# A change to a kernel

A Trainium2 kernel in raw Bass. Each change is traced through the code before it is run; then its result is given, and at the end why.

## The inputs

The reference program's inputs, by name, type and shape:

~~~text
x: float32 [1, 128, 256]
ctx_768: float32 [1, 12544, 192]
L0_xattn_Wq: float32 [256, 256]
L0_xattn_bq: float32 [256]
L0_xattn_Wk: float32 [192, 256]
L0_xattn_bk: float32 [256]
L0_xattn_Wv: float32 [192, 256]
L0_xattn_bv: float32 [256]
L0_xattn_W1: float32 [256, 512]
L0_xattn_b1: float32 [512]
L0_xattn_W2: float32 [512, 256]
L0_xattn_b2: float32 [256]
L0_attn_c_attn_w: float32 [256, 768]
L0_attn_c_attn_b: float32 [768]
L0_attn_c_proj_w: float32 [256, 256]
L0_attn_c_proj_b: float32 [256]
L0_ffn_Wg: float32 [256, 8]
L0_ffn_bg: float32 [8]
L0_ffn_W1: float32 [8, 256, 1024]
L0_ffn_b1: float32 [8, 1024]
L0_ffn_W2: float32 [8, 1024, 256]
L0_ffn_b2: float32 [8, 256]
L1_xattn_Wq: float32 [256, 1024]
L1_xattn_Wk: float32 [192, 1024]
L1_xattn_Wv: float32 [192, 1024]
L1_xattn_Wo: float32 [1024, 256]
L1_xattn_bo: float32 [256]
L1_attn_W: float32 [256, 256]
L1_ffn_router_kernel_DE: float32 [256, 8]
L1_ffn_kernel_gating_EDF: float32 [8, 256, 512]
L1_ffn_kernel_up_EDF: float32 [8, 256, 512]
L1_ffn_kernel_down_EFD: float32 [8, 512, 256]
~~~

## The kernel

This version passes the check below. Parts that the changes do not touch are left out, as marked.

~~~python
from contextlib import ExitStack
import numpy as np
import concourse.bass as bass
from concourse import mybir
F32 = mybir.dt.float32
F16 = mybir.dt.float16
ALU = mybir.AluOpType
ACT = mybir.ActivationFunctionType
AX = mybir.AxisListType
P = 128
EPS = 1e-5
H = 16
VS = 32.0
# ... lines 14 to 17 left out
        self.engine, self.sem, self.n = engine, sem, 0
# ... lines 19 to 22 left out
def bc(ap, axis, shape):
    return ap.unsqueeze(axis).to_broadcast(shape)
def by_rows(region, a, n):
    return region[:, 0:a * n].rearrange("p (a n) -> p a n", a=a)
def perceiver_kernel(nc, d, out):
    _, N_TOK, D = d["x"].shape
    _, M, C = d["ctx_768"].shape
# ... lines 30 to 33 left out
    NT = M // P
# ... lines 35 to 40 left out
    CLEN = CH * P
    assert CLEN == MAXB * MAXC
    CB = C - P
    NF, NF1 = F0 // P, F1 // P
    with ExitStack() as ctx:
        def sb(name, shape, dt):
            return ctx.enter_context(nc.sbuf_tensor(name, shape, dt))
        def sem(name):
            return ctx.enter_context(nc.semaphore(name))
# ... lines 50 to 68 left out
        W = sb("W", [P, 15680], F32)
# ... lines 70 to 73 left out
        att = sb("att", [P, 1024], F32)
        ident = sb("ident", [P, P], F32)
# ... lines 76 to 78 left out
        by16 = sb("by16", [P, H], F32)
# ... lines 80 to 83 left out
        ps = ctx.enter_context(nc.psum_tensor("ps", [P, 8, 512], F32))
# ... lines 85 to 88 left out
        def dram(name, shape, dt=F16):
            return nc.dram_tensor(name, shape, dt, kind="Internal").ap()
# ... lines 91 to 109 left out
        constants, rows_blank, keys_const = sem("constants"), sem("rows_blank"), sem("keys_const")
# ... lines 111 to 119 left out
        max_scored, max_reduced, max_copied, max_merged, maxima_made, shift_made, shift_turned, rows_made = (
            sem(n) for n in ("max_scored", "max_reduced", "max_copied", "max_merged", "maxima_made", "shift_made",
                             "shift_turned", "rows_made"))
        late_scored, late_reduced = sem("late_scored"), sem("late_reduced")
        keys_summed, keys_hi, keys_low = (sem(n) for n in ("keys_summed", "keys_hi", "keys_low"))
# ... lines 125 to 131 stand in the diff
        low_placed = sem("low_placed")
        outT_made, outT_turned = sem("outT_made"), sem("outT_turned")
        tail_blank, cp_blank = sem("tail_blank"), sem("cp_blank")
        sa_centred, sa_exped, sa_turned, sa_copied = (
# ... lines 136 to 153 left out
        def row_select(name):
            return ident[0:8, BR[name]:BR[name] + 1].to_broadcast([8, P])
        class XA:
            pass
        L0, L1 = XA(), XA()
        L0.n, L0.dh, L0.hp, L0.inner = 0, 16, 8, 256
        L0.wq, L0.wk, L0.wv = W[:, 0:512], W[:, 512:1024], W[:, 1024:1536]
        L0.wk16 = wv16[:, :, 256:512]
        L0.wv_low = wv16[:, 3, 0:256], wv16[:, 3, 512:768]
        L0.running = W[:, 5568:7360].bitcast(F16).rearrange("p (h k) -> p h k", h=H // 4)
        L0.k_parts = [W[:, 9152 + 448 * n:9152 + 448 * (n + 1)].bitcast(F16) for n in range(6)]
        L0.copied = [p16_flat[:, n * CLEN:(n + 1) * CLEN] for n in range(3)]
        L0.dram = dram("keys0_hi", (256, M)), dram("keys0_low", (256, M))
        L0.apart, L0.shift_rows = 4, slice(96, 128)
        L1.n, L1.dh, L1.hp, L1.inner = 1, 64, 2, 1024
        L1.wq, L1.wk = stage[:, 0:2048], stage[:, 2048:4096]
        L1.wv, L1.wo = stage[:, 0:2048], stage[:, 2048:4096]
        L1.wv_low = wv16[:, 3, :], q_max[:, 0:1024]
        L1.wk16 = spare.rearrange("p (a n) -> p a n", a=4)
        L1.running = W[:, 8960:14336].bitcast(F16).rearrange("p (h k) -> p h k", h=H // 2)
        L1.k_parts = ([p16_flat[:, n * CLEN:(n + 1) * CLEN] for n in range(4)]
                      + [W[:, 14784 + 448 * n:14784 + 448 * (n + 1)].bitcast(F16) for n in range(2)])
        L1.copied = [r.bitcast(F16) for r in (att[:, 0:672], W[:, 7168:7840], W[:, 7840:8512])]
        L1.dram = dram("keys1_hi", (1024, M)), dram("keys1_low", (1024, M))
        L1.apart, L1.shift_rows = 1, slice(64, 96)
        L0.merge_after, L1.merge_after = 2, 1
        L0.low_after, L1.low_after = 1, 2
        for L in (L0, L1):
            L.nI = L.inner // P
            L.nB = NCH * L.nI
        L0.k0, L1.k0 = 0, L0.nB
        L0.ng, L1.ng = 1, 2
        for L in (L0, L1):
# ... lines 187 to 190 left out
        SECOND_SHIFT = 8
        L0.gw, L1.gw = 256, 512
        L1.vw, L1.per_bank = 2 * L1.dh + 2, 3
# ... lines 194 to 208 left out
        shift_hi, shift_pair = small[:, 176:184].bitcast(F16), small[:, 144:176]
# ... lines 210 to 239 left out
        TURNS = (turns_of0(), turns_of1())
# ... lines 241 to 258 left out
        for L in (L0, L1):
# ... lines 260 to 277 left out
        def part_stores(L, c, g=0):
            last = L.k0 + L.place[c, (g + 1) * (L.nI // L.ng) - 1]
            return [16 * ((last - n) // 3 + 1) for n in range(3)]
        def turn_left(L, i):
# ... lines 282 to 292 left out
            if is_direct(L, h):
                left = [(max_reduced, N_RED[L.n, n, h])]
                return left + [(max_copied, N_COP[L.n, n, h - L.apart])] if L is L1 else left
            return [(max_copied, N_COP[L.n, n, h])]
        KW0_HOMES = stage[:, 0:3584], W[:, 1536:5120]
        KW0 = [r[:, 1792 * k:1792 * (k + 1)].bitcast(F16).rearrange("p (s k) -> p s k", s=4)
               for r in KW0_HOMES for k in range(2)]
        p_whole = [r[:, 1024 * k:1024 * (k + 1)] for r in (p16_flat.bitcast(F32), W[:, 5568:7616]) for k in range(2)]
        VW0, G0 = L0.dh + 1, H // 2
# ... lines 302 to 305 left out
        v_in = [W[:, 11840 + n * VROW:11840 + (n + 1) * VROW] for n in range(3)]
        values_dram = dram("values0", (NCH, P, 2, VROW), F32)
        O0_BANK, T0_BANK = 6, 7
        PAIRS0 = NT // 2
        assert NT % 2 == 0
        late_keys = [W[:, CLEN // 2 * n:CLEN // 2 * (n + 1)].bitcast(F16) for n in range(3)]
        late_parts = W[:, 5120:5120 + G0 * 2 * NCH].rearrange("p (h c) -> p h c", h=G0)
# ... lines 313 to 323 left out
        def bank0(g, t):
            return t % 2 * 2 if g == 0 else t % 3 * 2
        def scored0(n):
            return n // NCH * NT + (n % NCH + 1) * CH
# ... lines 328 to 339 stand in the diff
        def p_split(part, b, j):
            o = (2 * part + b) * 1024 + j * 512
            return p16_flat[:, o:o + 512]
        E0_STAGE = stage[:, 0:2048], stage[:, 2048:4096]
        E0_VALUES = W[:, 11200:13248], W[:, 13248:15296]
        E0_KEYS = W[:, 0:2048], W[:, 2048:4096]
        E0_PROBS = W[:, 4096:6144], p16_flat.bitcast(F32)
        EXPERT0 = 2 * (E0_STAGE, E0_VALUES, E0_KEYS, E0_PROBS)
        F1W = 2 * F1
        def raw1(e, n):
            if e < 6:
                return (ctxT_a_hi, ctxT_a_lo, ctxT_b)[n][:, 2 * F1W * e:2 * F1W * (e + 1)].bitcast(F32)
            return W[:, F1W * (3 * (e - 6) + n):F1W * (3 * (e - 6) + n + 1)]
# ... lines 353 to 365 left out
        wa, wr = by_rows(W[:, 14336:14848], 2, D), by_rows(W[:, 14848:14864], 2, NE)
# ... lines 367 to 372 left out
        v_tok = att[:, 512:512 + D + 16]
# ... lines 374 to 396 left out
        def sync(sp):
            def load_blocks(s, region, src):
                a, n = src.shape[0] // P, src.shape[1]
                sp.dma_start(by_rows(region, a, n), src.rearrange("(a p) n -> p a n", p=P)).then_inc(s, 16)
            def load_split(s, region, src):
                n = src.shape[1]
                sp.dma_start(region[:, 0:n], src[0:P, :]).then_inc(s, 16)
                sp.dma_start(region[0:CB, n:2 * n], src[P:C, :]).then_inc(s, 16)
# ... lines 405 to 410 left out
            def store_keys(L, b):
                c, i = L.blocks[b]
                n = L.k0 + b
                rows, ks = slice(i * P, (i + 1) * P), slice(c * CLEN, (c + 1) * CLEN)
                sp.wait_ge(keys_hi, n + 1)
                sp.dma_start(L.dram[0][rows, ks], k_part(L, b, 0)).then_inc(st_hi[n % 3], 16)
                sp.wait_ge(keys_low, n + 1)
                sp.dma_start(L.dram[1][rows, ks], k_part(L, b, 1)).then_inc(st_low[n % 3], 16)
# ... lines 419 to 439 left out
            def load_values0(n):
# ... lines 441 to 443 left out
                if n >= 3:
                    sp.wait_ge(weighed, weighed0(n - 3))
                sp.dma_start(v_in[n % 3], values_dram[c, :, g, :]).then_inc(ld_val[n % 3], 16)
            def load_keys1(n):
                g, c = n // NCH, n % NCH
                wait_stores(L1, c, g)
                if n >= 2:
                    sp.wait_ge(scored, n_scored1((n - 2) // NCH, ((n - 2) % NCH + 1) * CH - 1, 1))
# ... lines 452 to 454 left out
                ks, rows = slice(c * CLEN, (c + 1) * CLEN), slice(g * 512, (g + 1) * 512)
# ... lines 456 to 521 left out
            sp.wait_ge(scored, 2 * NT)
            load_expert0(0)
            load_expert0(2)
            sp.wait_ge(weighed, NT)
# ... lines 526 to 555 left out
            for n in range(2, 2 * NCH):
                load_keys1(n)
                for e, u in LOADS1.get(n - NCH, ()):
                    sp.wait_ge(values_summed, NT + chunks_used(e) * CH)
                    load_part1(e, u)
            sp.wait_ge(scored, n_scored1(1, (NCH - 1) * CH - 1, 1))
# ... lines 562 to 564 left out
            sp.wait_ge(values_summed, 2 * NT)
# ... lines 566 to 570 left out
        def gpsimd(pool):
# ... lines 572 to 613 left out
            pool.tensor_scalar(bk_scaled, cols[:, bk:bk + 2], VS, None, ALU.mult).then_inc(bk_made, 1)
            pool.wait_ge(bk_made, 1)
            for g in range(2):
                pool.wait_ge(q_hi, g + 1)
                pool.tensor_tensor(q_two[:, g * 1024:(g + 1) * 1024].rearrange("p (h q) -> p h q", h=8),
                                   bc(q_rest[:, g, :], 1, [P, 8, P]), bc(head16[:, :], 2, [P, 8, P]),
                                   ALU.mult).then_inc(q_low, 1)
                pool.wait_ge(q_low, g + 1)
            hi, low, stack = (t.rearrange("p (g s n) -> p g s n", g=2, s=4) for t in (q_max, q_two, q_one))
            for i in range(4):
                rows = slice(32 * i, 32 * (i + 1))
# ... lines 625 to 668 left out
            for j in range(2):
                rows = slice(64 * j, 64 * (j + 1))
# ... lines 671 to 701 left out
        def tensor(pe):
            def mm(out_, lhsT, rhs, start, stop, **kw):
                return pe.matmul(out_, lhsT, rhs, start=start, stop=stop, **kw)
# ... lines 705 to 707 left out
            def turn_xn(k, bank):
                pe.wait_ge(ln_xn, k + 1)
                pe.transpose(ps[:, bank, 0:P], xn[:, 0:P], ident[:, :])
                pe.transpose(ps[:, bank, P:2 * P], xn[:, P:2 * P], ident[:, :]).then_inc(ln_turned, 1)
            def project_q(L):
                wq = by_rows(L.wq, 2, L.inner)
                pe.wait_ge(ld_w, PROJ_IN[L.n])
                pe.wait_ge(ln_made, 1 if L is L0 else 4)
# ... lines 716 to 738 left out
            def project_keys(L, b, slot):
# ... lines 740 to 754 left out
                for n, (k0, k1) in enumerate(banks):
                    rows = slice(n * CB, (n + 1) * CB)
# ... lines 757 to 774 left out
            def score_pair(L, c, h, slots):
                b = L.place[c, h // L.hp]
                pe.wait_ge(keys_hi, L.k0 + b + 1)
                for n in range(MAXB):
                    for j in range(2):
                        rows, hj = slice(64 * j, 64 * (j + 1)), h + j * L.apart
# ... lines 781 to 784 left out
            def first_pass(L):
                for i, (kind, n, h) in enumerate(TURNS[L.n]):
# ... lines 787 to 789 left out
                    if slot == 3 and BEFORE[L.n][i] is None:
                        pe.wait_ge(q_low, 4) if L is L1 else pe.wait_ge(q_hi, 2)
# ... lines 792 to 795 left out
                    elif kind == "keys":
                        if L is L0 and n == 0:
                            pe.wait_ge(ld_bias, COLS_IN)
                            pe.transpose(ps[:, 3, 0:P], col_in, ident[:, :]).then_inc(cols_turned, 1)
# ... lines 800 to 802 left out
                    elif is_direct(L, h):
                        if n == 0:
                            pe.wait_ge(q_hi, h // L.hp + 1 if L is L0 else 4)
                        if L is L1 and i == len(TURNS[1]) - 1:
                            pe.wait_ge(shift_made, 3)
                            pe.wait_ge(keys_low, L.k0 + L.nB - 1)
                            mm(ps[L.shift_rows, 0, 0:P], shift_pair, ident[:, :], True, True).then_inc(shift_turned, 1)
                        score_pair(L, n, h - L.apart, PAIR[L.n][i - 1:i + 1])
                if L is L0:
                    run_on(T0_BANK, 20)
                    pe.wait_ge(shift_made, 1)
                    pe.wait_ge(values0_out, 4 * NCH)
                    mm(ps[L.shift_rows, O0_BANK, 0:P], shift_pair, ident[:, :], True, True).then_inc(shift_turned, 1)
            def score0(g, t):
                i, n = g * NT + t, g * NCH + t // CH
                bank = bank0(g, t)
                if g and t == 2:
                    pe.wait_ge(late_reduced, len(LATE))
                elif i >= 2:
                    pe.wait_ge(exped, i - 1 if g == 0 or t < 2 else i - 2)
# ... lines 823 to 829 left out
            def weigh0(g, t):
                i, n = g * NT + t, g * NCH + t // CH
                pe.wait_ge(exped, i + 1)
# ... lines 833 to 841 left out
                if t % 2:
                    ins.then_inc(weighed, 1)
# ... lines 844 to 851 left out
            def attend0():
# ... lines 853 to 869 left out
                pe.wait_ge(shift_made, 2)
                mm(ps[L0.shift_rows, T0_BANK, 0:P], shift_pair, ident[:, :], True, True).then_inc(shift_turned, 1)
# ... lines 872 to 880 left out
                for k in range(4):
                    ins = pe.transpose(ps[:, T0_BANK, k * P:(k + 1) * P], att[:, 512 + k * P:512 + (k + 1) * P],
                                       ident[:, :])
                ins.then_inc(outT_turned, 1)
            def score1(g, t, j):
                i, n = (g * NT + t) * 2 + j, g * NCH + t // CH
                if i >= 3:
                    pe.wait_ge(low_made, i - 2)
# ... lines 889 to 896 left out
                    qs = slice((8 * g + hh) * P, (8 * g + hh + 1) * P)
                    o = s_bank(i)[:, k * P:(k + 1) * P]
                    mm(o, both[:, hh, own], q_one[:, qs], True, False)
                    ins = mm(o, hi[:, hh, own], q_two[:, qs], False, True)
# ... lines 901 to 917 stand in the diff
                    ins = mm(o[:, 0:L1.dh + 2], p_split(1, b, h // 4)[:, hh], v4[:, h, 0:L1.dh + 2], False,
                             t == NT - 1, **kw)
                ins.then_inc(weighed, 1)
            def attend1():
# ... lines 922 to 925 left out
                for i in range(2 * NT + 1):
                    g, t = i // NT, i % NT
                    if i < 2 * NT:
                        if i == 1:
                            pe.wait_ge(max_copied, len(N_COP))
                        if i >= 2:
# ... lines 932 to 947 stand in the diff
                    else:
                        pe.wait_ge(att_made, 2)
                        for k in range(4):
                            ins = pe.transpose(ps[:, 3, k * P:(k + 1) * P], att[:, k * P:(k + 1) * P], ident[:, :])
                        ins.then_inc(wo_turned, 1)
                    if i:
                        weigh1((i - 1) // NT, (i - 1) % NT)
            pe.wait_ge(constants, 1)
            turn_xn(0, 6)
            project_q(L0)
            pe.wait_ge(ident16_made, 1)
# ... lines 959 to 962 left out
            for i in range(2):
                ins = pe.transpose(ps[:, 0, i * P:(i + 1) * P], att[:, i * P:(i + 1) * P], ident[:, :])
            ins.then_inc(step_pe, 1)
            def add_causal(r):
                mm(ps[:, 4 + r, :], ident[:, :], bc(causal[:, :], 1, [P, 4, P]), True, False, skip_group_check=True)
# ... lines 968 to 986 left out
            for bank, first in ((1, 0), (3, 2)):
# ... lines 988 to 997 left out
            for a in range(2):
                for j in range(2):
                    for r in range(4):
                        rows, n = slice(32 * r, 32 * (r + 1)), 2 * a + j
                        ins = mm(ps[:, 4 + r, n * P:(n + 1) * P], q_half[rows, j, a, :], kT[rows, a, :], False, True,
                                 skip_group_check=True)
# ... lines 1004 to 1065 left out
            for e in range(NE + 1):
                if e < NE:
                    hidden0(e)
                if e == 0:
                    pe.wait_ge(gate_made, 1)
                    pe.transpose(ps[0:8, 0, 0:P], g_w, ident[:, :]).then_inc(step_pe, 1)
# ... lines 1072 to 1086 left out
            for n, parts in enumerate(((4,), (5, 6), (7,))):
                pe.wait_ge(att_parts, n + 1)
# ... lines 1089 to 1111 left out
            pe.transpose(ps[:, 2, 0:P], mask, ident[:, :]).then_inc(step_pe, 1)
            pe.wait_ge(step_dve, D_KEPT)
            pe.transpose(ps[:, 5, 0:P], prob, ident[:, :]).then_inc(step_pe, 1)
# ... lines 1115 to 1169 left out
        def scalar(act):
            def exp(out_, in_, scale=1.0):
                return act.activation(out_, in_, ACT.Exp, scale=scale)
            def copy_xnT(k, bank):
                act.wait_ge(ln_turned, k + 1)
                act.copy(xnT[:, :, :], ps[:, bank, 0:2 * P].rearrange("p (a b) -> p a b", a=2)).then_inc(ln_made, 1)
# ... lines 1176 to 1181 left out
            def keys_out(L, b, slot):
# ... lines 1183 to 1193 left out
                else:
                    ins = act.copy(dst, src)
                ins.then_inc(keys_hi, 1)
            def copy_maxima(L, c, h, slot):
                banks = 2 if L is L0 else 3
                src = ps[:, 2 * slot:2 * slot + banks, 0:MAXC]
                act.wait_ge(max_scored, n_max(L, c, h if L is L0 else h + 1))
# ... lines 1201 to 1206 left out
                act.copy(dst.rearrange("p (n k) -> p n k", n=banks), src).then_inc(max_copied, 1)
            def values0_copy(c, u, slot):
                a, b = VPARTS[u]
                src = ps[:, 2 * slot, :].rearrange("p (g h c) -> p g h c", g=2, c=L0.dh)
# ... lines 1211 to 1214 left out
                act.copy(dst[:, :, :, 0:L0.dh], src[:, :, 0:(b - a) * G0, :]).then_inc(values0_out, 1)
            def first_pass(L):
                for i, (kind, n, h) in enumerate(TURNS[L.n]):
                    if kind == "ab":
# ... lines 1219 to 1221 left out
                        act.copy(ctxT_a_hi[:, n * CLEN:(n + 1) * CLEN],
                                 ps[:, i % 4 * 2, :].bitcast(F16)[:, 0:CLEN]).then_inc(hi_out, 1)
                    elif kind == "keys":
                        if L is L0 and n == 0:
                            act.wait_ge(cols_turned, 1)
                            act.copy(cols[:, :], ps[:, 3, 0:P]).then_inc(cols_made, 1)
                            act.wait_ge(bk_made, 1)
                        keys_out(L, n, PAIR[L.n][i])
# ... lines 1230 to 1235 stand in the diff
            def attend0():
                first_pass(L0)
                load_exp_table()
                for g in range(2):
                    for t in range(NT):
                        i, bank = g * NT + t, bank0(g, t)
                        act.wait_ge(scored, i + 1)
                        if i >= 4:
                            act.wait_ge(weighed, i // 2 - 1)
                        exp(p_whole[i % 4].rearrange("p (b k) -> p b k", b=2), ps[:, bank:bank + 2, :],
# ... lines 1246 to 1259 stand in the diff
                            act.copy(v_tile(i)[:, :, 0:L1.dh],
                                     v_bank(i).rearrange("p (h c) -> p h c", h=8)).then_inc(values_hi_act, 1)
                        for j in range(2):
                            bank = s_bank(2 * i + j)
                            act.wait_ge(scored, n_scored1(g, t, j))
                            if i >= 2:
# ... lines 1266 to 1271 stand in the diff
                if second:
                    act.wait_ge(gate_pr, 3)
                    exp(g_pr, g_pr).then_inc(gate_exped, 1)
            copy_xnT(0, 6)
# ... lines 1276 to 1285 left out
            act.copy(v_tok[:, 0:D], ps[:, 2, 0:D]).then_inc(step_act, 1)
            for r in range(4):
# ... lines 1288 to 1290 left out
                if r:
                    act.wait_ge(sa_turned, r)
                    act.copy(sa_probT[:, 4 * (r - 1):4 * r, :].rearrange("p n q -> p (n q)"), ps[:, r - 1, :]).then_inc(sa_copied, 1)
            act.wait_ge(sa_turned, 4)
            act.copy(sa_probT[:, 12:16, :].rearrange("p n q -> p (n q)"), ps[:, 3, :]).then_inc(sa_copied, 1)
# ... lines 1296 to 1315 left out
            for e in range(NE):
                gelu0(e)
                if e == 0:
                    act.wait_ge(step_pe, PE_WT)
                    act.copy(wT, ps[0:8, 0, 0:P]).then_inc(step_act, 1)
# ... lines 1321 to 1327 left out
            act.activation(L1.wk16[CB:P, 2, :], wk_b, ACT.Copy, scale=VS).then_inc(wk_scaled, 1)
# ... lines 1329 to 1333 left out
            for j in range(2):
                rows = slice(64 * j, 64 * (j + 1))
                act.activation(by_head[rows, :, :, j, :], q4[rows], ACT.Copy, scale=0.125).then_inc(q_hi, 1)
            attend1()
            for n, (a, b, bank) in enumerate(((0, 4, 3), (4, 7, 0), (7, 8, 1))):
                act.wait_ge(wo_turned, n + 1)
                act.copy(attT1[:, a:b, :], ps[:, bank, 0:(b - a) * P].rearrange("p (a q) -> p a q", q=P)).then_inc(wo_in, 1)
            act.wait_ge(step_pe, PE_WROWS)
            act.copy(w_rows, ps[:, 7, 0:D]).then_inc(step_act, 1)
# ... lines 1343 to 1346 left out
            act.copy(kept_maskT[:, P:2 * P], ps[:, 2, 0:P]).then_inc(step_act, 1)
            act.wait_ge(step_pe, PE_KEPT)
            act.copy(kept_maskT[:, 0:P], ps[:, 5, 0:P]).then_inc(step_act, 1)
# ... lines 1350 to 1358 left out
        def vector(dve):
            settle = Settle(dve, dve_own)
            def ts(out_, a, s1, s2, op0, op1=None):
                if op1 is None:
                    return dve.tensor_scalar(out_, a, s1, None, op0)
                return dve.tensor_scalar(out_, a, s1, s2, op0, op1)
            def tt(out_, a, b, op):
                return dve.tensor_tensor(out_, a, b, op)
            def layernorm(k):
# ... lines 1368 to 1370 left out
                ts(rstd, mv[:, 1:2], EPS, None, ALU.add).then_inc(ln_var, 1)
                dve.wait_ge(ln_rstd, k + 1)
                ts(xn[:, :], x[:, :], mv[:, 0:1], rstd, ALU.subtract, ALU.mult).then_inc(ln_xn, 1)
            def residual(bank, value, n):
                dve.wait_ge(step_pe, value)
                tt(x[:, :], ps[:, bank, 0:D], x[:, :], ALU.add).then_inc(x_made, 1)
                dve.wait_ge(x_made, n)
            def split_chunk(c):
# ... lines 1379 to 1381 left out
                tt(ctx16[c % 4][:, :, C:2 * C], whole, ctx16[c % 4][:, :, 0:C], ALU.subtract).then_inc(ctx_split, 1)
            def keys_low_out(L, b, slot):
# ... lines 1384 to 1389 left out
                if L is L0:
                    i = b % L.nI
                    ins = dve.scalar_tensor_tensor(out=low, in0=src, scalar=bk_scaled[:, i:i + 1], in1=hi,
                                                   op0=ALU.add, op1=ALU.subtract)
                else:
                    ins = tt(low, src, hi, ALU.subtract)
                ins.then_inc(keys_low, 1)
            def merge(L, c, h):
# ... lines 1398 to 1402 left out
                tt(own, own, L.copied[m % 3], ALU.max).then_inc(max_merged, 1)
            def first_pass(L):
                turns, first_maxima = TURNS[L.n], maxima1(0)
                for i in range(len(turns) + 2):
# ... lines 1407 to 1413 left out
                    elif kind == "lo":
                        dve.wait_ge(lo_turned, n + 1)
                        dve.tensor_copy(ctxT_a_lo[:, n * CLEN:(n + 1) * CLEN],
                                        ps[:, i % 4 * 2, :].bitcast(F16)[:, 0:CLEN]).then_inc(lo_out, 1)
                        if n == 0:
# ... lines 1419 to 1425 stand in the diff
                            ins = dve.tensor_reduce(mpart[:, among(L, h), n:n + 1], ps[:, 2 * pair:2 * pair + 2, 0:MAXC],
                                                    AX.XY, ALU.max)
                        else:
                            ins = dve.tensor_reduce(mpart[:, h // 2, n:n + 1], ps[:, 2 * pair + 1, 0:MAXC], AX.X, ALU.max)
# ... lines 1430 to 1432 left out
                    if 0 <= i - L.merge_after < len(turns):
# ... lines 1434 to 1436 left out
                        if L is L1 and kind == "max" and is_direct(L, h) and L.place[n, h // L.hp] > GB1 + 2:
                            next(first_maxima, None)
                if L is L0:
# ... lines 1440 to 1442 left out
                    for _ in range(4):
                        w //= 2
                        settle(tt(L.running[:, :, 0:w], L.running[:, :, 0:w], L.running[:, :, w:2 * w], ALU.max))
# ... lines 1446 to 1450 left out
            def shift0(g):
                own = slice(G0 * g, G0 * (g + 1))
                mx, hi16 = mx_all[:, own], shift_hi[:, own]
                settle(ts(mx, mx, -1.0 / VS, EXP_SHIFT, ALU.mult, ALU.add))
                settle(dve.tensor_copy(hi16, mx))
                dve.tensor_copy(shift_pair[:, own], hi16)
                tt(shift_pair[:, H + G0 * g:H + G0 * (g + 1)], mx, hi16, ALU.subtract).then_inc(shift_made, 1)
            def place_shift0(g, bank):
                rows, heads = L0.shift_rows, slice(G0 * g, G0 * (g + 1))
                dve.wait_ge(shift_turned, g + 1)
                dve.wait_ge(rows_blank, 1)
                tt(q_one[rows, g * 1024:(g + 1) * 1024].rearrange("p (h q) -> p h q", h=8),
                   bc(ps[rows, bank, 0:P], 1, [32, 8, P]), bc(by16[rows, heads], 2, [32, 8, P]),
                   ALU.mult).then_inc(rows_made, 1)
# ... lines 1465 to 1475 left out
            def maxima1(g):
                pairs, own = slice(4 * g, 4 * (g + 1)), slice(8 * g, 8 * (g + 1))
                last, mx, hi16 = small[:, 376 + 4 * g:380 + 4 * g], mx_all[:, own], shift_hi[:, own]
                running = L1.running[:, pairs, :]
                of_group = [key for key in N_COP if key[0] == 1 and key[2] // 8 == g]
                dve.wait_ge(max_merged, max(N_MRG[key] for key in of_group if key in N_MRG))
                dve.wait_ge(max_reduced, max(N_RED[1, c, h + 1] for _, c, h in of_group))
                settle(tt(running[:, :, 0:MAXC], running[:, :, 0:MAXC], running[:, :, MAXC:2 * MAXC], ALU.max))
                yield
                heads = running.rearrange("p u (n k) -> p u n k", n=3)[:, :, 0:3:2, :]
                w = MAXC
                for _ in range(3):
                    w //= 2
                    settle(tt(heads[:, :, :, 0:w], heads[:, :, :, 0:w], heads[:, :, :, w:2 * w], ALU.max))
                    yield
                dve.tensor_reduce(last, mpart[:, pairs, :], AX.X, ALU.max)
                dve.tensor_reduce(mx.rearrange("p (u j) -> p u j", j=2), heads[:, :, :, 0:w], AX.X,
                                  ALU.max).then_inc(maxima_made, 1)
                dve.wait_ge(maxima_made, 3 + g)
                yield
                reduced = mx.rearrange("p (u j) -> p u j", j=2)[:, :, 1]
                settle(tt(reduced, reduced, last, ALU.max))
                settle(ts(mx, mx, -1.0 / VS, EXP_SHIFT, ALU.mult, ALU.add))
                yield
# ... lines 1500 to 1511 stand in the diff
                dve.wait_ge(cols_made, 1)
                for g in range(2):
                    settle(ts(qT[:, g, :], ps[:, 7, g * P:(g + 1) * P], col("L0_xattn_bq", g), 0.25, ALU.add, ALU.mult))
                    settle(dve.tensor_copy(q_part[:, g, :], qT[:, g, :]))
                    tt(q_rest[:, g, :], qT[:, g, :], q_part[:, g, :], ALU.subtract)
                    tt(q_max[:, g * 1024:(g + 1) * 1024].rearrange("p (h q) -> p h q", h=8),
                       bc(q_part[:, g, :], 1, [P, 8, P]), bc(head16[:, :], 2, [P, 8, P]), ALU.mult).then_inc(q_hi, 1)
# ... lines 1519 to 1532 stand in the diff
                dve.tensor_copy(att[:, 512:1024], ps[:, O0_BANK, :]).then_inc(outT_made, 1)
                dve.wait_ge(outT_turned, 1)
                o = ps[:, T0_BANK, :].rearrange("p (h c) -> p h c", h=H)
                inv = small[:, 16:32]
                settle(ts(inv, o[:, :, L0.dh], VS, None, ALU.mult))
# ... lines 1538 to 1563 stand in the diff
                dve.wait_ge(att_made, 2)
            def attend0():
                first_pass(L0)
                dve.wait_ge(values0_out, 4 * NCH)
                dve.memset(cp, 0.0).then_inc(cp_blank, 1)
                late_maxima()
                settle(dve.tensor_reduce(quarter, head16[:, :].rearrange("p (a j) -> p j a", j=2), AX.X, ALU.add))
                ts(quarter, quarter, 0.25, None, ALU.mult)
                dve.memset(ones32, 1.0)
# ... lines 1573 to 1593 stand in the diff
                g3, q3 = (t.rearrange("p (e j) -> p e j", e=NE) for t in (grid, eq))
                logits = ps[:, bank, 0:NE]
                dve.wait_ge(gate_in, k + 1)
                settle(dve.tensor_reduce(mxe, logits, AX.X, ALU.max))
                ts(g_pr, logits, mxe, None, ALU.subtract).then_inc(gate_pr, 1)
                dve.wait_ge(gate_exped, k + 1)
                settle(dve.tensor_reduce(tot, g_pr, AX.X, ALU.add))
                settle(dve.reciprocal(tot, tot))
                settle(ts(g_pr, g_pr, tot, None, ALU.mult))
                pj, pe_ = bc(g_pr, 1, [P, NE, NE]), bc(g_pr, 2, [P, NE, NE])
                tt(g3, pj, pe_, ALU.is_gt)
                settle(tt(q3, pj, pe_, ALU.is_equal))
                settle(tt(q3, q3, lower[:, :, :], ALU.mult))
                settle(tt(g3, g3, q3, ALU.add))
                settle(dve.tensor_reduce(rank, g3, AX.X, ALU.add))
                last = ts(rank, rank, 1.5, None, ALU.is_lt)
                if second:
                    settle(dve.tensor_reduce(mxe, g_pr, AX.X, ALU.max))
                    ts(g_pr, g_pr, mxe, None, ALU.subtract).then_inc(gate_pr, 1)
# ... lines 1613 to 1615 left out
                settle(tt(g_w, g_pr, rank, ALU.mult))
                settle(dve.tensor_reduce(tot, g_w, AX.X, ALU.add))
                if not second:
                    settle(ts(tot, tot, 1e-6, None, ALU.add))
                settle(dve.reciprocal(tot, tot))
                ts(g_w, g_w, tot, None, ALU.mult).then_inc(gate_made, 1)
                dve.wait_ge(gate_made, k + 1)
            def add_expert(p, first):
# ... lines 1624 to 1626 left out
                dve.scalar_tensor_tensor(out=x[:, :], in0=ps[:, 6 + b, 0:D], scalar=g[:, e:e + 1], in1=x[:, :],
                                         op0=ALU.mult, op1=ALU.add).then_inc(exp_added, 1)
# ... lines 1629 to 1632 left out
            dve.tensor_copy(ident16[:, :], ident[:, :]).then_inc(ident16_made, 1)
# ... lines 1634 to 1641 left out
            ts(sa_attT[:, 1, :], ps[:, 0, P:2 * P], col("L0_xattn_bv", 1), None, ALU.add).then_inc(step_dve, 1)
# ... lines 1643 to 1657 left out
            for r in range(4):
# ... lines 1659 to 1661 left out
                tt(sa_prob[:, 4 * r:4 * (r + 1), :], scores, bc(own, 2, [P, 4, P]), ALU.subtract).then_inc(sa_centred, 1)
            for r in range(4):
# ... lines 1664 to 1667 left out
                tt(sa_out[:, own], ps[:, r, 0:P], per_sum[:, own], ALU.mult).then_inc(sa_scaled, 1)
# ... lines 1669 to 1673 left out
            def split_hidden(e, k):
# ... lines 1675 to 1680 left out
                tt(low, hT2[e % 2][:, own, :], hi, ALU.subtract).then_inc(h_split, 1)
# ... lines 1682 to 1709 left out
            for j in range(2):
                rows = slice(64 * j, 64 * (j + 1))
                dve.scalar_tensor_tensor(out=low[0:CB, :, :, j, :], in0=q4[rows], scalar=0.125, in1=hi[rows, :, :, j, :],
                                         op0=ALU.mult, op1=ALU.subtract).then_inc(q_low, 1)
# ... lines 1714 to 1717 left out
            ts(wsum, wsum, 0.01, None, ALU.mult).then_inc(step_dve, 1)
# ... lines 1719 to 1723 left out
            ts(tmx, tmx, -1.0 / 16, None, ALU.mult).then_inc(step_dve, 1)
# ... lines 1725 to 1728 left out
            dve.scalar_tensor_tensor(out=mask, in0=prob, scalar=0.01, in1=prob, op0=ALU.is_lt,
                                     op1=ALU.mult).then_inc(step_dve, 1)
            dve.wait_ge(step_dve, D_MASK)
            tt(prob, prob, mask, ALU.subtract).then_inc(step_dve, 1)
# ... lines 1733 to 1738 left out
            dve.scalar_tensor_tensor(out=x[:, :], in0=ps[:, 3, 0:D], scalar=spr, in1=x[:, :], op0=ALU.mult,
                                     op1=ALU.add).then_inc(x_made, 1)
# ... lines 1741 to 1745 left out
            tt(xT_parts[1], xnT[:, :, :], xT_parts[0], ALU.subtract).then_inc(x_split, 1)
            for p in range(NE):
# ... lines 1748 to 1753 left out
                if e < SPLIT:
# ... lines 1755 to 1757 left out
                    tt(low, fuse[b], hi, ALU.subtract).then_inc(hid_made, 1)
                else:
                    tt(flat, up, sg, ALU.mult).then_inc(hid_made, 1)
# ... lines 1761 to 1769 left out
_OUTS = [((1, 128, 256), "float32")]
def kernel(**inputs):
# ... lines 1772 to 1781 left out
    shape, dtype = _OUTS[0]
# ... lines 1783 to 1786 left out
~~~

## The check

Each version is built for the chip and then run in the instruction-level simulator with its race detector on. The run must end, and the outputs must be finite and agree with the reference within bounds. A version can fail by a data race, a semaphore race, a deadlock, NaN or inf, wrong values, a read of memory that it has not written, or a refusal by the build. The simulator fills memory that was never written with NaN and refuses most reads of bytes that still belong to an earlier tile. The race detector takes semaphore waits and drains, with what follows from them, as order. Queue order serves between TensorE's matmuls and transposes, except in the row-tile case below; on another engine it does not order a compute instruction's write after an earlier compute instruction's read, whatever the distance. It also counts as data races, when nothing orders them, two engines on one PSUM bank and 32-partition quadrant, reads included; two matmuls from different row tiles of one tiling mode into one bank and quadrant; and two Pool instructions in which different Q7 cores both read or both write the same 16 partitions, the cores being counted from each operand's start partition. A wait on an engine's compute instruction covers its earlier compute instructions. Most reads of SBUF or PSUM bytes last written under another tensor's name are refused, padding included.

## Change 1, to the kernel above

~~~diff
--- before.py
+++ after.py
@@ -125,7 +125,7 @@
         values_summed, values_hi, values_hi_act, values_made = (
             sem(n) for n in ("values_summed", "values_hi", "values_hi_act", "values_made"))
         values0_summed, values0_out = sem("values0_summed"), sem("values0_out")
-        sums_read = sem("sums_read")
+        sums_read, sums_copied, sums_added = sem("sums_read"), sem("sums_copied"), sem("sums_added")
         scored, exped, low_made, weighed, att_made = (
             sem(n) for n in ("scored", "exped", "low_made", "weighed", "att_made"))
         wo_turned, wo_in, att_parts = sem("wo_turned"), sem("wo_in"), sem("att_parts")
@@ -328,12 +328,22 @@
         KW1 = [[W[:, o:o + 3584].bitcast(F16).rearrange("p (h k) -> p h k", h=8) for o in (7168 * n, 7168 * n + 3584)]
                for n in range(2)]
         O1_BANK = 5
+        SHIFT1_HOME = ps[L1.shift_rows, 7, 2 * L1.vw:2 * L1.vw + P]
         def s_bank(i):
             return ps[:, i % 3, :]
         def v_bank(i):
             return ps[:, 3 + i % 2, 0:L1.gw]
+        def act_copies(i):
+            return i % 2 == 1 or i < SECOND_SHIFT or i == NT
+        def n_copies(i):
+            by_act = sum(act_copies(k) for k in range(i + 1))
+            return by_act if act_copies(i) else i + 1 - by_act
         def n_scored1(g, t, j):
             return 2 * NT + (g * NT + t) * 2 + j + 1
+        RAW1 = W[:, 14864:15254], W[:, 15254:15644], att[:, 512:772]
+        def sums_of(b, region):
+            nh = min(L1.per_bank, 8 - b * L1.per_bank)
+            return region[:, 0:nh * L1.vw].rearrange("p (h c) -> p h c", h=nh)
         def out_cols(h):
             o = (h % L1.per_bank) * L1.vw
             return ps[:, O1_BANK + h // L1.per_bank, o:o + L1.vw]
@@ -901,17 +911,17 @@
                 ins.then_inc(scored, 1)
             def weigh1(g, t):
                 i, b = g * NT + t, t % 2
-                pe.wait_ge(exped, n_scored1(g, t, 1))
                 pe.wait_ge(values_made, i + 1)
-                pe.wait_ge(low_made, 2 * i + 2)
                 if t == 0 and g == 0:
                     pe.wait_ge(max_copied, len(N_COP))
                     pe.wait_ge(max_reduced, len(N_RED))
                 v4 = v_tile(i)
                 kw = dict(skip_group_check=True)
                 for h in range(8):
+                    if h % 4 == 0:
+                        pe.wait_ge(low_made, 2 * i + h // 4 + 1)
                     if t == 0 and g and h % L1.per_bank == 0:
-                        pe.wait_ge(sums_read, h // L1.per_bank + 1)
+                        pe.wait_ge(*((sums_read, 1), (sums_copied, 1), (sums_read, 2))[h // L1.per_bank])
                     o = out_cols(h)
                     hh = slice(h % 4 * P, (h % 4 + 1) * P)
                     mm(o, p_split(0, b, h // 4)[:, hh], v4[:, h, :], t == 0 and h % L1.per_bank == 0, False, **kw)
@@ -932,16 +942,15 @@
                             pe.wait_ge(values_made, i - 1)
                         if i == SECOND_SHIFT:
                             pe.wait_ge(shift_made, 4)
-                            pe.wait_ge(low_made, 2 * i - 2)
-                            mm(ps[L1.shift_rows, 2 * i % 3, 0:P], shift_pair, ident[:, :], True,
-                               True).then_inc(shift_turned, 1)
+                            mm(SHIFT1_HOME, shift_pair, ident[:, :], False, True,
+                               skip_group_check=True).then_inc(shift_turned, 1)
                         if i == FIRST:
                             pe.wait_ge(low_placed, 1)
                         value_products(v_bank(i), t, L1.wv_low, slice(g * L1.gw, (g + 1) * L1.gw)).then_inc(values_summed, 1)
                         if i == 0:
                             pe.wait_ge(q_placed, 2)
                             pe.wait_ge(rows_made, 3)
-                        if i == SECOND_SHIFT:
+                        if i == NT:
                             pe.wait_ge(rows_made, 4)
                         for j in range(2):
                             score1(g, t, j)
@@ -1230,6 +1239,8 @@
                     elif kind == "values":
                         values0_copy(n, h, PAIR[L.n][i])
                     elif kind == "max" and not is_direct(L, h):
+                        if L is L1 and i == len(TURNS[1]) - 2:
+                            load_exp_table()
                         copy_maxima(L, n, h, PAIR[L.n][i])
             def load_exp_table():
                 exp(small[:, 10:11], minus_half[:, :])
@@ -1246,14 +1257,13 @@
                             1.0 / VS).then_inc(exped, 1)
             def attend1():
                 first_pass(L1)
-                load_exp_table()
                 for n, value in enumerate(part_stores(L1, NCH - 1, 1)):
                     act.wait_ge(st_hi[n], value)
                     act.wait_ge(st_low[n], value)
                 for g in range(2):
                     for t in range(NT):
                         i = g * NT + t
-                        if i % 2:
+                        if act_copies(i):
                             act.wait_ge(values_summed, i + 1)
                             if i >= 2:
                                 act.wait_ge(weighed, NT + i - 1)
@@ -1266,6 +1276,9 @@
                                 act.wait_ge(weighed, NT + i - 1)
                             exp(p_split(0, t % 2, j), bank, 1.0 / VS)
                             exp(bank, bank, 1.0 / VS).then_inc(exped, 1)
+                        if i == NT:
+                            act.wait_ge(weighed, 2 * NT)
+                            act.copy(sums_of(1, RAW1[1]), sums_of(1, ps[:, O1_BANK + 1, :])).then_inc(sums_copied, 1)
             def gate(k, second):
                 act.wait_ge(gate_pr, 1 if k == 0 else 2)
                 exp(g_pr, g_pr).then_inc(gate_exped, 1)
@@ -1419,7 +1432,7 @@
                             place_q0()
                     elif kind == "max" and is_direct(L, h):
                         if L is L1 and i == len(turns) - 1:
-                            add_shifts(0, 0)
+                            add_shifts(0, ps[L1.shift_rows, 0, 0:P])
                         dve.wait_ge(max_scored, n_max(L, n, h))
                         pair = PAIR[L.n][i]
                         if L is L0:
@@ -1500,12 +1513,12 @@
                 settle(dve.tensor_copy(hi16, mx))
                 dve.tensor_copy(shift_pair[:, own], hi16)
                 tt(shift_pair[:, H + 8 * g:H + 8 * (g + 1)], mx, hi16, ALU.subtract).then_inc(shift_made, 1)
-            def add_shifts(g, bank):
+            def add_shifts(g, turned):
                 rows, heads = L1.shift_rows, slice(8 * g, 8 * (g + 1))
                 dve.wait_ge(shift_turned, 3 + g)
                 dve.wait_ge(rows_blank, 3)
                 tt(q_two[rows, g * 1024:(g + 1) * 1024].rearrange("p (h q) -> p h q", h=8),
-                   bc(ps[rows, bank, 0:P], 1, [32, 8, P]), bc(by16[rows, heads], 2, [32, 8, P]),
+                   bc(turned, 1, [32, 8, P]), bc(by16[rows, heads], 2, [32, 8, P]),
                    ALU.mult).then_inc(rows_made, 1)
             def place_q0():
                 dve.wait_ge(q_projected, 2)
@@ -1519,14 +1532,13 @@
             def split_values1(i):
                 v4 = v_tile(i)
                 vp = v_bank(i).rearrange("p (h c) -> p h c", h=8)
-                if i % 2 == 0:
+                if act_copies(i):
+                    dve.wait_ge(values_hi_act, n_copies(i))
+                else:
                     dve.wait_ge(values_summed, i + 1)
-                    if i >= 2:
-                        dve.wait_ge(weighed, NT + i - 1)
+                    dve.wait_ge(weighed, NT + i - 1)
                     dve.tensor_copy(v4[:, :, 0:L1.dh], vp).then_inc(values_hi, 1)
-                    dve.wait_ge(values_hi, i // 2 + 1)
-                else:
-                    dve.wait_ge(values_hi_act, i // 2 + 1)
+                    dve.wait_ge(values_hi, n_copies(i))
                 tt(v4[:, :, L1.dh + 2:L1.vw], vp, v4[:, :, 0:L1.dh], ALU.subtract).then_inc(values_made, 1)
             def normalise0():
                 dve.wait_ge(weighed, NT)
@@ -1538,26 +1550,37 @@
                 settle(dve.reciprocal(inv, inv))
                 tt(att[:, 0:D].rearrange("p (h c) -> p h c", h=H), o[:, :, 0:L0.dh], bc(inv, 2, [P, H, L0.dh]),
                    ALU.mult).then_inc(att_made, 1)
-            def normalise1(g):
+            def normalise1():
                 dh, vw, gw, per = L1.dh, L1.vw, L1.gw, L1.per_bank
                 inv = small[:, 224:232]
-                dve.wait_ge(weighed, NT + (g + 1) * NT)
-                for h0 in range(0, 8, per):
-                    nh = min(per, 8 - h0)
-                    o = ps[:, O1_BANK + h0 // per, 0:nh * vw].rearrange("p (h c) -> p h c", h=nh)
-                    a = att[:, g * gw + h0 * dh:g * gw + (h0 + nh) * dh].rearrange("p (h c) -> p h c", h=nh)
+                dve.wait_ge(weighed, 3 * NT)
+                for b in range(3):
+                    h0 = b * per
+                    o = sums_of(b, ps[:, O1_BANK + b, :])
+                    nh = o.shape[1]
+                    a = att[:, gw + h0 * dh:gw + (h0 + nh) * dh].rearrange("p (h c) -> p h c", h=nh)
                     i = inv[:, h0:h0 + nh]
                     ts(i, o[:, :, dh], VS, None, ALU.mult)
                     settle(dve.tensor_copy(a, o[:, :, 0:dh]))
-                    if g:
-                        dve.reciprocal(i, i)
-                        settle(tt(a, o[:, :, dh + 2:vw], a, ALU.add))
-                        tt(a, a, bc(i, 2, [P, nh, dh]), ALU.mult).then_inc(att_parts, 1)
-                    else:
-                        tt(a, o[:, :, dh + 2:vw], a, ALU.add).then_inc(sums_read, 1)
+                    dve.reciprocal(i, i)
+                    settle(tt(a, o[:, :, dh + 2:vw], a, ALU.add))
+                    tt(a, a, bc(i, 2, [P, nh, dh]), ALU.mult).then_inc(att_parts, 1)
+            def read_sums1(b):
+                dve.wait_ge(weighed, 2 * NT)
+                dve.tensor_copy(sums_of(b, RAW1[b]), sums_of(b, ps[:, O1_BANK + b, :])).then_inc(sums_read, 1)
             def divide1():
+                dh, vw, per = L1.dh, L1.vw, L1.per_bank
                 inv = small[:, 224:232]
-                dve.wait_ge(sums_read, 3)
+                dve.wait_ge(sums_read, 2)
+                dve.wait_ge(sums_copied, 1)
+                for b in range(3):
+                    h0, o = b * per, sums_of(b, RAW1[b])
+                    nh = o.shape[1]
+                    ts(inv[:, h0:h0 + nh], o[:, :, dh], VS, None, ALU.mult)
+                    tt(att[:, h0 * dh:(h0 + nh) * dh].rearrange("p (h c) -> p h c", h=nh), o[:, :, dh + 2:vw],
+                       o[:, :, 0:dh], ALU.add).then_inc(sums_added, 1)
+                    yield
+                dve.wait_ge(sums_added, 3)
                 settle(dve.reciprocal(inv, inv))
                 a = att[:, 0:L1.gw].rearrange("p (h c) -> p h c", h=8)
                 tt(a, a, bc(inv, 2, [P, 8, L1.dh]), ALU.mult).then_inc(att_made, 1)
@@ -1573,21 +1596,23 @@
                 normalise0()
             def attend1():
                 first_pass(L1)
-                second_maxima = maxima1(1)
+                second_maxima, first_sums = maxima1(1), divide1()
                 for g in range(2):
                     for t in range(NT):
                         i = g * NT + t
                         if i == SECOND_SHIFT:
-                            add_shifts(1, 2 * i % 3)
+                            add_shifts(1, SHIFT1_HOME)
                         split_values1(i)
                         for j in range(2):
                             dve.wait_ge(exped, n_scored1(g, t, j))
                             tt(p_split(1, t % 2, j), s_bank(2 * i + j), p_split(0, t % 2, j),
                                ALU.subtract).then_inc(low_made, 1)
                             next(second_maxima, None)
-                        if i == NT + 3:
-                            divide1()
-                    normalise1(g)
+                            if i == NT:
+                                read_sums1(2 * j)
+                        if i > NT:
+                            next(first_sums, None)
+                normalise1()
             def gate(k, bank, second):
                 mxe, tot, rank = small[:, 256:257], small[:, 257:258], small[:, 264:272]
                 grid, eq = small[:, 272:336], small[:, 336:400]
~~~

### Trace

1. Hunks, in order.
- Two semaphores are added: `sums_copied`, `sums_added`.
- `SHIFT1_HOME` is added (PSUM bank 7, partitions 64-95, columns from `2 * L1.vw`), with `act_copies`, `n_copies`, `RAW1` (two pieces of W, one of `att`) and `sums_of`.
- `weigh1` loses its `exped` wait, splits its `low_made` wait by half, and gates its banks on `sums_read`/`sums_copied`.
- PE `attend1` moves the second shift transpose from bank 1 to bank 7 with start False, drops a `low_made` wait, and moves `rows_made, 4` from `i == SECOND_SHIFT` to `i == NT`.
- ACT: the exp table load comes earlier, value copies follow `act_copies`, and bank 6 is copied at `i == NT`.
- DVE: `add_shifts` takes an access pattern, `split_values1` uses the new counts, `normalise1` keeps only group 1, `read_sums1` is new, and `divide1` becomes a generator.

2. Sizes. `L1.k_parts` pieces of 448 fp32 words hold CLEN = 896 halves, so CH = 7. NT is a multiple of 7 and is asserted even, so NT is at least 14 and `SECOND_SHIFT` = 8 lies inside group 0. `L1.vw` is 130 and `per_bank` is 3: heads 0-2 go to bank 5, heads 3-5 to bank 6, heads 6-7 to bank 7 columns 0-259. `SHIFT1_HOME` is columns 260-387, inside the 512-column bank.

3. `weigh1` waits. Is `exped` still implied? DVE waits `exped, n_scored1(g, t, j)` before the subtraction that increments `low_made`. `low_made >= 2i+1` therefore covers half 0 of both p parts, and `2i+2` covers half 1. At h = 0..3 the code uses `p_split(.., 0)`, at h = 4..7 `p_split(.., 1)`. The removal is covered by the remaining waits.

4. Does the shift matmul with start False overwrite? `weigh1(0)` at PE turn i = 1 issues h = 6 with start True, over 128 partitions of bank 7. The Trainium skill's PSUM page says that this clears the written bits of the whole bank in the written quadrants. Later matmuls set only columns 0-259. At i = 8 columns 260-387 are still clear, so the value is an overwrite. Partial sums of heads 6 and 7 keep their bits because start is False. The values are right.

5. Is `shift_made` 4 reached in time? `second_maxima` has six yields and gets two `next` calls per turn; the seventh call, at i = 3, finishes it. PE's wait at i = 8 is satisfied.

6. Who else touches bank 7 while DVE reads `SHIFT1_HOME`? DVE at i = 8 runs `add_shifts(1, SHIFT1_HOME)`: it waits `shift_turned, 4`, then reads bank 7, partitions 64-95, and increments `rows_made` to 4. PE at i = 8 does this in order: the shift matmul, `value_products(v_bank(8))` in bank 3, `score1` for indices 16 and 17 in banks 1 and 2, then `if i: weigh1(...)`, which is `weigh1(0, 7)`. Its heads 6 and 7 write bank 7 over all partitions, the quadrant 64-95 included.

7. Which wait holds `weigh1(0, 7)` until that DVE read is done?
- `values_made, 8`: incremented by `split_values1(7)`, which precedes `add_shifts` on DVE.
- `low_made, 15` and `low_made, 16`: the two subtractions of DVE turn 7, also earlier.
- `score1` waits `low_made, i - 2`, that is 14 and 15: earlier again.
- The wait `values_made, i - 1` at i = 8 is 7: earlier.
- `rows_made, 4` formerly stood before this turn's `score1`; it now stands under `if i == NT`, so 14 at the soonest.
The first PE wait that needs DVE past `add_shifts` is `values_made, 9` in `weigh1(0, 8)`, at turn 9.

8. Could something indirect order it? Scores 16 and 17 feed ACT's exp, whose `exped` goes to DVE, not back to PE before `weigh1(0, 7)`. The left-out lines 889-896 in `score1` are unseen; the printed lines give no reason for a DVE wait there. The addresses differ (columns 0-259 against 260-387), but the check counts any two engines on one bank and quadrant, and the PSUM page says that disjoint columns of one bank and quadrant still collide. So a TensorE write and a VectorE read of bank 7, quadrant 2, stand unordered. The intervening value products and scores give only time, not an order.

9. Does writing `q_two` early conflict? `add_shifts(1, ..)` writes columns 1024-2047; group 0's scores read heads 0-7, columns 0-1023. Group 1's scores start at i = NT, behind `rows_made, 4`. That move is sound for q_two; only the bank was lost.

10. Value copies. For i = 0..7 ACT copies and `n_copies(i)` is i + 1; at i = 8 DVE copies and its count is 1; at i = 9 ACT's count is 9; at i = 10 DVE's is 2. At i = 14 (taking NT = 14) ACT's is 12, after 9, 11, 13. Each semaphore keeps a single incrementing engine. DVE's subtraction follows ACT's copy, which waited on `values_summed`. The counts agree.

11. Group change. `weighed, 2 * NT` is `weigh1(NT - 1)`, issued at PE turn NT after its scores. DVE reads banks 5 and 7 (`read_sums1(0)`, `(2)`), ACT bank 6. PE's `weigh1(NT)` waits `sums_read` 1, `sums_copied` 1, `sums_read` 2 before its first write to each bank. At turn NT + 1 the scores need `low_made` up to 2·NT + 1, which precedes `read_sums1(0)` on DVE. No cycle appears.

12. `RAW1` space. W 14864-15643 lies in the two last `L1.k_parts`; ACT waits for their stores before its first `exped`, and DVE reaches `read_sums1` only behind `exped`. `wa`, `wr` end at 14864. Third piece: `att` 512-771, overwritten only in `normalise1`, behind `divide1`'s reads by the whole second group; `sums_added, 3` was awaited on DVE. The generator is resumed at turns NT + 1 onward, finishing at the fourth resumption, so `att_made` 2 comes.

13. Operands: `bc(turned, ..)` has one PSUM input and an SBUF second input, legal on VectorE. The earlier `load_exp_table` touches only SBUF and settles nothing in PSUM.

14. Forecast. The finding of steps 6-8 holds whatever the timing, if order is judged by waits: nothing printed puts `add_shifts(1, SHIFT1_HOME)` before the bank 7 matmuls of `weigh1(0, 7)`. No build refusal, deadlock or wrong value was found ahead of it. A PSUM bank conflict, reported as a data race, is expected; the remaining doubt is the unseen lines of `score1`.

Verdict before the run: it fails with a data race (chance of passing: 9 in 100).

### Result

The version failed with a data race.

~~~text
PsumBankConflict: PSUM bank conflict (core 0): PE WRITE(ps) and the earlier DVE READ(ps) both use PSUM bank 7, partitions 64-95, and nothing orders them: the earlier instruction is DVE instruction #921 and engine PE is only synchronized with DVE instructions through #920.
Prior Instruction I-24825 : DVE TensorTensor wait:S[rows_blank]>=3 out=[dt.float16@q_all_set+660480:[[10240, 32], [1, 1024]]] in=[dt.float32@ps_set+265988:[[4096, 32], [0, 8], [1, 128]], dt.float32@by16_set+1032:[[16, 32], [1, 8], [0, 128]]] op=AluOpType.mult  update:S[rows_made]++1
Current Instruction I-10214 :  PE Matmult out=[dt.float32@ps_set+3584:[[4096, 128], [1, 130]]] in=[dt.float16@v16_set+1820:[[2080, 128], [1, 130]], dt.float16@p16_set+1792:[[4096, 128], [1, 128]]] start_tensor_calc=False stop_tensor_calc=False tile_size=(128, 128) tile_position=(0, 0) 
~~~

## Trying a fix

Trace steps 6-8 found this fault. DVE instruction #921 is `add_shifts(1, SHIFT1_HOME)`, and PE knows DVE only through #920. The 130-column matmul is a `weigh1(0, 7)` write to bank 7. It needs `rows_made` 4 first; waiting at head 6 leaves turn 8's scores ahead of it.

~~~diff
--- before.py
+++ after.py
@@ -923,4 +923,6 @@
                     if t == 0 and g and h % L1.per_bank == 0:
                         pe.wait_ge(*((sums_read, 1), (sums_copied, 1), (sums_read, 2))[h // L1.per_bank])
+                    if i == SECOND_SHIFT - 1 and h == 2 * L1.per_bank:
+                        pe.wait_ge(rows_made, 4)
                     o = out_cols(h)
                     hh = slice(h % 4 * P, (h % 4 + 1) * P)
~~~

The wait puts the DVE read of bank 7 before head 6 of `weigh1(0, 7)`, and queue order carries it to later heads and turns. `add_shifts` precedes `split_values1(8)` and needs only the shift matmul, already issued, so no cycle appears. The `rows_made` wait at `i == NT` stays, now satisfied earlier. The remaining risk is a fault hidden at the group change, around `RAW1` or the bank copies, where the printed waits look complete. Chance of passing: 86 in 100.

The patched version passed the check.

The pass confirms that this wait cures the fault on the simulator; the patched version was not run on a chip. The forecast's "needs only the shift matmul" is false: `add_shifts` also waits for `rows_blank` 3. Given up is the overlap of heads 6 and 7 of `weigh1(0, 7)` with that read; the wait at `i == NT` is now redundant. The rest of the change stays, no hunk of it tested alone.

## Why change 1 failed

The deciding rule, in the check and the Trainium skill's PSUM page: two engines on one bank and quadrant must be ordered, even at disjoint columns. The kernel before the change put the second shift in bank 2·8 % 3 = 1, which `weigh1` does not use, and awaited `rows_made, 4` before that turn's scores.

A chip would be harmed whenever the accesses overlap: the page reports error 1004 and mostly wrong data for colliding reads.

The trace in hindsight. Steps 6 to 8 decided it, with the right pair and cause. Step 7 is false in one place: "The first PE wait that needs DVE past `add_shifts` is `values_made, 9` in `weigh1(0, 8)`". Score 19 in the same turn 9 comes earlier and waits for `low_made` 19 − 2 = 17, the first subtraction of VectorE's turn 8. Both come after `weigh1(0, 7)`, so the finding stands. Step 8 rested on the left-out lines of `score1`; the message settles that doubt.

Step 12's margin "by the whole second group" is overstated: `divide1` reads the third piece at turn NT + 3, and the awaited `sums_added, 3` orders the overwrite after that read.

The patched version keeps the start-False write of step 4 and the counts, group change and `RAW1` of steps 10 to 12, so its pass is consistent with them. It does not test the wait at `i == NT` in step 9, since `rows_made` 4 is already awaited at turn 8.

To carry over. When a scratch result moves into free columns of a PSUM bank that TensorE keeps accumulating in, check that the other engine's read is awaited before the next matmul into that bank and quadrant. When a wait such as `rows_made, 4` is moved later, check which bank reuse it also guarded.
